# A change to a kernel

A Trainium2 kernel in raw Bass. Each change is traced through the code before it is run; then its result is given, and at the end why.

## The inputs

From the reference program:

~~~python
kernel_name = 'mk_hybrid_d2_jaxref_r8_3f3c28'
~~~

The reference program's inputs, by name, type and shape:

~~~text
L0_attn_a_x: float32 [4, 1024, 128]
L0_attn_a_W_in: float32 [128, 128]
L0_attn_a_b_in: float32 [128]
L0_attn_a_log_A: float32 [16, 8]
L0_attn_a_B_p: float32 [16, 8]
L0_attn_a_C_p: float32 [16, 8]
L0_attn_a_W_out: float32 [128, 128]
L0_attn_a_b_out: float32 [128]
L0_attn_a_gamma: float32 [128]
L0_attn_a_beta: float32 [128]
L0_attn_b_Wq: float32 [128, 128]
L0_attn_b_bq: float32 [128]
L0_attn_b_Wk: float32 [128, 128]
L0_attn_b_bk: float32 [128]
L0_attn_b_Wv: float32 [128, 128]
L0_attn_b_bv: float32 [128]
L0_ffn_gate: float32 [128, 8]
L0_ffn_experts_w1: float32 [8, 128, 512]
L0_ffn_experts_w2: float32 [8, 512, 128]
L0_ffn_experts_w3: float32 [8, 128, 512]
L1_attn_a_Wq: float32 [128, 128]
L1_attn_a_bq: float32 [128]
L1_attn_a_Wk: float32 [128, 128]
L1_attn_a_bk: float32 [128]
L1_attn_a_Wv: float32 [128, 128]
L1_attn_a_bv: float32 [128]
L1_attn_a_Wp: float32 [128, 128]
L1_attn_a_bp: float32 [128]
L1_attn_a_rel_bias_table: float32 [32, 16]
L1_attn_b_w_qkv: float32 [128, 3072]
L1_attn_b_w_out: float32 [1024, 128]
L1_attn_b_ln_g: float32 [128]
L1_attn_b_ln_b: float32 [128]
L1_attn_b_mem_beta: float32 [1, 16, 1, 1]
L1_ffn_w_router: float32 [128, 4]
L1_ffn_w_v: float32 [4, 128, 1024]
L1_ffn_w_proj: float32 [4, 512, 128]
~~~

## The kernel

This version passes the check below. Parts that the changes do not touch are left out, as marked.

~~~python
from contextlib import ExitStack
import concourse.bass as bass
from concourse import mybir
F32 = mybir.dt.float32
U32 = mybir.dt.uint32
I32 = mybir.dt.int32
ALU = mybir.AluOpType
ACT = mybir.ActivationFunctionType
AX_X = mybir.AxisListType.X
P = 128
BATCH, SEQ = 4, 1024
NT = BATCH * SEQ // P
# ... lines 13 to 19 left out
    def sb(self, name, shape, dt=F32):
        return self.ctx.enter_context(self.nc.sbuf_tensor(f"{self.prefix}_{name}", shape, dt))
    def ps(self, name, shape, dt=F32):
# ... lines 23 to 45 left out
def bl(ap, n):
    return ap.unsqueeze(2).to_broadcast([ap.shape[0], ap.shape[1], n])
# ... lines 48 to 51 left out
class Norm:
# ... lines 53 to 60 left out
    def dve_rstd(self, dve):
        dve.wait_ge(self.std_ready, 1)
        self.nc.vector.reciprocal(self.RS[:], self.std[:]).then_inc(self.rs_ready, 1)
        dve.wait_ge(self.rs_ready, 1)
    def dve_rows(self, c):
        for k in range(CT):
            n = c * CT + k
            last = self.nc.vector.tensor_scalar(self.xn[:, k, :], tile_of(self.g.X, n),
                                                tile_of(self.g.MV, n)[:, 0:1], self.RS[:, bass.ds(n, 1)],
                                                ALU.subtract, ALU.mult)
# ... lines 71 to 73 left out
        last = nc.vector.bn_stats(raw[:, k, :], tile_of(g.X, c * CT + k))
    ch.link(last)
    for k in range(CT):
        last = nc.vector.bn_aggr(g.mv4[:, k, :], raw[:, k, :])
    ch.link(last)
    return nc.vector.tensor_copy(g.MV[:, bass.ds(c * CT, CT), :], g.mv4[:])
def ssm_layer(nc, g, x, w_in_t, b_in, log_a, b_p, c_p, w_out_t, b_out, gamma, beta):
    with ExitStack() as ctx:
# ... lines 82 to 101 left out
        made, params_turned, params_ready, e_ready, setup = (s.sem(n) for n in ("made", "params_turned", "params_ready", "e_ready", "setup"))
# ... lines 103 to 110 left out
        with nc.Block() as block:
# ... lines 112 to 211 left out
            def _(pe):
# ... lines 213 to 224 left out
                def output_bias(c):
                    if c >= 2:
                        pe.wait_ge(z_ready, c - 1)
                    nc.tensor.matmul(ps_o[c % 2][:], g.ones[0:1, :], bc(brow[:], CT),
                                     start=True, stop=False, skip_group_check=True)
                def output(c):
                    pe.wait_ge(y_ready, c + 1)
                    for k in range(CT):
                        last = nc.tensor.matmul(ps_o[c % 2][:, k, :], y[:, c % 2, k * P:k * P + P], woc[:], start=False, stop=True,
                                                skip_group_check=True)
# ... lines 235 to 256 left out
            def _(dve):
# ... lines 258 to 266 left out
                def input_scale(k):
                    lo, hi = GROUPS[k][0] * CT, GROUPS[k][1] * CT
                    dve.wait_ge(std_in, k + 1)
                    nc.vector.reciprocal(RS[:, lo:hi], std[:, lo:hi]).then_inc(rs_in, 1)
                    dve.wait_ge(rs_in, k + 1)
                    nc.vector.scalar_tensor_tensor(NB[:, lo:hi], g.MV[:, lo:hi, 0], -1.0, RS[:, lo:hi], ALU.mult, ALU.mult).then_inc(nb_in, 1)
                def constants():
# ... lines 274 to 277 left out
                    nc.vector.reciprocal(cols[:, 4:5], cols[:, 7:8]).then_inc(setup, 1)
# ... lines 279 to 300 left out
                def output_scale(c):
# ... lines 302 to 304 left out
                    nc.vector.reciprocal(ro[:, c % 2, :], so[:, c % 2, :]).then_inc(ro_ready, 1)
# ... lines 306 to 351 left out
def expert_layer(nc, g, name, experts, top, weights, gate_w, up_of, down, result=None):
# ... lines 353 to 356 left out
    SLOTS = K + E - 1
# ... lines 358 to 362 left out
    with ExitStack() as ctx:
# ... lines 364 to 389 left out
        held, past_mid, tok, second, spare = (s.sb(n, [P, SLOTS]) for n in ("held", "past_mid", "tok", "second", "spare"))
# ... lines 391 to 401 left out
        ps = s.ps("ps", [P, 8, 512])
# ... lines 403 to 405 left out
        names = ("std_ready", "made", "steps_made", "later_ready", "ids_ready", "chain", "xn_ready", "xn_stored", "xn_turned", "xt_ready",
                 "gate_ready", "lg_ready", "lg_copied", "lg_turned", "hots_ready", "ranks_ready", "gap_ready", "ex_ready", "tiles_ready", "signs_ready", "halves_ready", "coded_ready", "summed", "sums_ready", "codes_ready", "experts_ready", "table_ready", "place_ready",
                 "up_copied", "x_turned", "xst_ready", "g_ready", "u_ready", "silu_ready", "hid_ready", "y_ready", "y_copied",
                 "first_added", "pool_first", "weighted", "x_ready", "x_added")
        S = {n: s.sem(n) for n in names}
# ... lines 411 to 422 left out
        with nc.Block() as block:
            @block.sync
            def _(sp):
# ... lines 426 to 435 left out
                if result is not None:
                    for c in range(NC_):
                        if pool_adds(c):
                            sp.wait_ge(S["x_ready"], c + 1 if top == 2 else c // 2 + 1)
# ... lines 440 to 444 left out
            def _(pool):
# ... lines 446 to 469 left out
                pool.sem_inc(S["made"], 1)
# ... lines 471 to 488 left out
                for c in range(NC_):
                    if pool_adds(c):
# ... lines 491 to 500 left out
                        nc.gpsimd.tensor_tensor(xc, xc, got[:, top - 1, c * CT:c * CT + CT, :], ALU.add).then_inc(S["x_ready"], 1)
# ... lines 502 to 560 left out
            def _(pe):
# ... lines 562 to 612 left out
                def up(n, first, bank):
                    for j in range(IB):
                        last = nc.tensor.matmul(ps[:, bank, j * P:j * P + P], up_w[:, n % WS, first + j * P:first + j * P + P], xst[:, n % 2, :], start=True, stop=True)
# ... lines 616 to 644 left out
            def _(dve):
                ch = Chain(dve, S["chain"])
                dve.wait_ge(S["std_ready"], 1)
                ch.link(nc.vector.reciprocal(rstd[:], std[:]))
                for c in range(NC_):
                    for t in range(c * CT, c * CT + CT):
                        last = nc.vector.tensor_scalar(xn[:, t, :], g.X[:, t, :], g.MV[:, t, 0:1], rstd[:, t:t + 1], ALU.subtract, ALU.mult)
# ... lines 652 to 656 left out
                for b in range(2):
                    dve.wait_ge(S["lg_turned"], b + 1)
                    half = slice(b * (NT // 2), b * (NT // 2) + NT // 2)
                    for r in range(top):
                        here = lg[:, half] if r else ps_l[:, half]
                        if r:
                            ch.link(nc.vector.scalar_tensor_tensor(lg[:, half], hot[:, 0, half], -3.0e38, ps_l[:, half], ALU.mult, ALU.add))
                        ch.link(nc.vector.tensor_reduce(best[:, r, half], here, AX_X, ALU.max))
                        ch.link(nc.vector.tensor_tensor(is_best[:, half], here, bl(best[:, r, half], E), ALU.is_equal))
                        ch.link(nc.vector.tensor_tensor(is_best[:, half], is_best[:, half], bc(countdown[:], NT // 2), ALU.mult))
                        ch.link(nc.vector.tensor_reduce(first[:, half], is_best[:, half], AX_X, ALU.max))
                        ch.link(nc.vector.tensor_tensor(hot[:, r, half], bc(countdown[:], NT // 2), bl(first[:, half], E), ALU.is_equal))
                if top == 2:
                    nc.vector.tensor_tensor(hots[:], hot[:, 0], hot[:, 1], ALU.add).then_inc(S["hots_ready"], 1)
                    nc.vector.tensor_tensor(wsum[:], best[:, 1], best[:, 0], ALU.subtract).then_inc(S["gap_ready"], 1)
# ... lines 672 to 679 left out
                ch.link(nc.vector.tensor_scalar(tiles[:], tiles[:], HALF, None, ALU.subtract))
                ch.link(nc.vector.tensor_tensor_scan(done[:], g.ones[:, 0:E], tiles[:], 0.0, ALU.mult, ALU.add))
                nc.vector.tensor_tensor(rank[:], upto[:], ps_rank, ALU.add)
                ch.link(nc.vector.scalar_tensor_tensor(start[:], done[:], -63.5 / P, tiles[:], ALU.add, ALU.subtract))
                ch.link(nc.vector.scalar_tensor_tensor(rank[:], bl(start[:], NT), float(P), rank[:], ALU.mult, ALU.add))
# ... lines 685 to 689 left out
                ch.link(nc.vector.tensor_scalar(tile_no[:], tile_no[:], HALF, None, ALU.subtract))
# ... lines 691 to 694 left out
                for k in range(K):
                    times = code_twice if by_vector(k) else code
                    nc.vector.tensor_scalar(coded[:, k, :], slot_hf[:], tile_all[:, k:k + 1], times[:, k % NT:k % NT + 1], ALU.is_equal, ALU.mult).then_inc(S["coded_ready"], 1)
                    if by_vector(k):
                        nc.vector.tensor_scalar(signs[:, k, :], col_id[:], rows_of[:, k:k + 1], 0.5, ALU.is_lt, ALU.subtract).then_inc(S["halves_ready"], 1)
                ch.link(nc.vector.tensor_tensor(past[:], bl(slot_id[0:1, :], E), bc(done[0:1], SLOTS), ALU.is_ge))
# ... lines 701 to 711 left out
                ch.link(nc.vector.scalar_tensor_tensor(tok[:], held[:], float(MID), past_mid[:], ALU.add, ALU.add))
                nc.vector.tensor_copy(token_at[:], tok[:]).then_inc(S["table_ready"], 1)
                ch.link(nc.vector.scalar_tensor_tensor(spare[:], held[:], 0.0, spare_row[:], ALU.is_equal, ALU.mult))
                if top == 2:
                    ch.link(nc.vector.tensor_scalar(second[:], codes[:, 1], 0.0, float(TOKENS), ALU.not_equal, ALU.mult))
                    ch.link(nc.vector.tensor_tensor(tok[:], tok[:], second[:], ALU.add))
                nc.vector.tensor_tensor(result_at[:], tok[:], spare[:], ALU.add).then_inc(S["place_ready"], 1)
                if top == 2:
                    dve.wait_ge(S["ex_ready"], 1)
                    ch.link(nc.vector.tensor_scalar_add(wsum[:], ex[:], 1.0))
                    ch.link(nc.vector.reciprocal(w_all[:, 0, :], wsum[:]))
# ... lines 723 to 750 left out
                def measure(c):
                    if pool_adds(c):
                        dve.wait_ge(S["x_ready"], c + 1 if top == 2 else c // 2 + 1)
# ... lines 754 to 768 left out
def landmark_layer(nc, g, wq, bq, wk, bk, wv, bv):
# ... lines 770 to 775 left out
    with ExitStack() as ctx:
# ... lines 777 to 792 left out
        loaded, made, spread = (s.sem(n) for n in ("loaded", "made", "spread"))
# ... lines 794 to 802 left out
        with nc.Block() as block:
# ... lines 804 to 809 left out
            def _(pool):
# ... lines 811 to 819 left out
                def row(n):
# ... lines 821 to 823 left out
                    last = nc.gpsimd.tensor_scalar(xn[:, c % 4, k, :], g.X[:, n, :], g.MV[:, n, 0:1], RS[:, n:n + 1], ALU.subtract, ALU.mult)
# ... lines 825 to 864 left out
            def _(pe):
# ... lines 866 to 879 left out
                def sum_tile(n):
                    b, t = n // TB, n % TB
                    bank = ps_sum[:, b % 2, :]
# ... lines 883 to 886 left out
                    nc.tensor.matmul(bank[:, 0:P], kk[:, n % 4, :], k3[:, n % 4, :], start=(t == 0), stop=(t == TB - 1), skip_group_check=True)
                    nc.tensor.matmul(bank[0:LM, P:2 * P], avg[:, WIN - PER * t:WIN - PER * t + LM], kk[:, n % 4, :],
                                     start=False, stop=(t == TB - 1), skip_group_check=True)
# ... lines 890 to 943 left out
            def _(dve):
                dve.wait_ge(std_ready, 1)
                nc.vector.reciprocal(RS[:], std[:]).then_inc(rstd_ready, 1)
                dve.wait_ge(rstd_ready, 1)
                for c in range(AHEAD):
                    for k in range(CT):
                        n = c * CT + k
                        last = nc.vector.tensor_scalar(xn[:, c, k, :], g.X[:, n, :], g.MV[:, n, 0:1], RS[:, n:n + 1], ALU.subtract, ALU.mult)
# ... lines 952 to 963 left out
                def weigh(n):
                    dve.wait_ge(exp_ready, n + 1)
                    nc.vector.reciprocal(rs[:, n, :], sums[:, n, :]).then_inc(rs_ready, 1)
# ... lines 967 to 1017 left out
def causal_layer(nc, g, wq, bq, wk, bk, wv, bv, wp, bp, table, wq_sw, bq_sw, wk_sw, bk_sw, rope, onehot):
    H, D = 16, 8
    TB = SEQ // P
    NP = 3
    KD = NP * NP * D
# ... lines 1023 to 1025 left out
    U = BATCH * NG
    SCALE = 1.0 / D ** 0.5
# ... lines 1028 to 1046 left out
    def halves_of(b):
        return [slice(0, CHUNK), slice(CHUNK, SEQ)] if b == 0 else [slice(0, SEQ)]
# ... lines 1049 to 1052 left out
    def walk(turn_x=idle, project=idle, split=idle, values=idle, turn_bias=idle, stack=idle, top=idle, join=idle, lower=idle,
# ... lines 1054 to 1088 left out
        for u in range(U):
            b, gr = u // NG, u % NG
            for bi in range(NB):
# ... lines 1092 to 1117 left out
                if b + 1 < BATCH:
# ... lines 1119 to 1133 left out
        turn_y(BATCH - 1, n + 1)
        out(BATCH - 1, n + 2)
    with ExitStack() as ctx:
# ... lines 1137 to 1153 left out
        vp = s.sb("vp", [P, 2, TB, H, D + 1])
# ... lines 1155 to 1167 left out
        ps = s.ps("ps", [P, 8, 512])
        dram_bias = nc.dram_tensor("scratch_bias", (H, 384), F32).ap()
        dram_toeplitz = nc.dram_tensor("scratch_toeplitz", (H, P, W2), F32).ap()
        dram_pieces = [nc.dram_tensor("scratch_q_piece", (2, NP, D, H, SEQ), BF).ap(), nc.dram_tensor("scratch_k_piece", (2, D, NP, H, SEQ), BF).ap()]
# ... lines 1172 to 1200 left out
        with nc.Block() as block:
            @block.sync
            def _(sp):
# ... lines 1204 to 1223 left out
                def stack(u):
# ... lines 1225 to 1229 left out
                    heads = slice(gr * G4, gr * G4 + G4)
                    q_rows = dram_pieces[0][b % 2].rearrange("a d h t -> (a d) h t")[:, heads]
                    k_rows = dram_pieces[1][b % 2].rearrange("d c h t -> (d c) h t")[:, heads]
                    sp.dma_start(stacks[0:KD, u % 3, 0], q_rows.unsqueeze(1).to_broadcast([NP * D, NP, G4, SEQ])).then_inc(stacks_loaded[u % 3], 16)
                    for a in range(NP):
                        sp.dma_start(stacks[a * NP * D:(a + 1) * NP * D, u % 3, 1], k_rows).then_inc(stacks_loaded[u % 3], 16)
# ... lines 1236 to 1248 left out
            def _(pool):
# ... lines 1250 to 1257 left out
                nc.gpsimd.memset(vp[:, :, :, :, D:D + 1], 1.0).then_inc(filled, 1)
# ... lines 1259 to 1262 left out
                def split(b, side):
# ... lines 1264 to 1273 left out
                    nc.gpsimd.tensor_tensor(full[:], full[:], piece[:, 0, :], ALU.subtract).then_inc(rest1, 1)
# ... lines 1275 to 1277 left out
                    nc.gpsimd.tensor_tensor(piece[:, 2, :], full[:], piece[:, 1, :], ALU.subtract).then_inc(piece3, 1)
                for b in range(BATCH):
                    if b:
                        pool.wait_ge(xt_ready, b)
                        for k in range(TB):
                            t = b * TB + k
                            last = nc.gpsimd.tensor_scalar(xn[:, k, :], g.X[:, t, :], g.MV[:, t, 0:1], norm_rs[:, t:t + 1], ALU.subtract, ALU.mult)
# ... lines 1285 to 1292 left out
            def _(act):
                nc.scalar.activation(norm_std[:], g.MV[:, :, 1], ACT.Sqrt, bias=g.eps[:, 0:1]).then_inc(std_ready, 1)
                def turn_bias(gr, n):
                    heads = slice(gr * G4 // 2, gr * G4 // 2 + G4 // 2)
# ... lines 1297 to 1319 left out
                def values(b, n):
                    act.wait_ge(slot_filled, n + 1)
                    nc.scalar.activation(vp[:, b % 2, :, :, 0:D], slot(n).rearrange("p a (t h d) -> p (a t) h d", t=CT, d=D), ACT.Copy).then_inc(vp_ready, 1)
# ... lines 1323 to 1351 left out
            def _(pe):
# ... lines 1353 to 1409 left out
                def scores(u, bi, j0):
# ... lines 1411 to 1419 left out
                    for j in range(j0, j0 + 2):
# ... lines 1421 to 1423 left out
                        last = nc.tensor.matmul(ps[:, tile_bank(i), lo - c0:hi - c0], stacks[:, u % 3, 1, j, kt * P:kt * P + P], stacks[:, u % 3, 0, j, lo:hi],
                                                start=True, stop=(lo == mid or by_vector(bi, j)), skip_group_check=True)
                        if lo < mid and not by_vector(bi, j):
                            for k in range(NP):
                                last = nc.tensor.matmul(ps[:, tile_bank(i), lo - c0:mid - c0], ident_bf[:], bias_kp[:, k, (u % NG * G4 + j) // 2, lo - kt * P:mid - kt * P],
                                                        start=False, stop=(k == NP - 1), skip_group_check=True)
                        last.then_inc(st_ready, 1)
                def products(u, bi):
# ... lines 1432 to 1440 left out
                    for j in range(G4):
                        i = u * NS + bi * G4 + j
                        pe.wait_ge(p_ready, i + 1)
                        nc.tensor.matmul(ps[32 * j:32 * j + D + 1, 7, lo - c0:hi - c0], vp[:, b % 2, kt, gr * G4 + j, :], pt[:, i % 8, lo - c0:hi - c0],
                                         start=(kt == 0), stop=(kt == 4 * q4 + 3), skip_group_check=True).then_inc(pv_done, 1)
# ... lines 1446 to 1468 left out
            def _(dve):
# ... lines 1470 to 1472 left out
                nc.vector.reciprocal(norm_rs[:], norm_std[:]).then_inc(rs_ready, 1)
                dve.wait_ge(rs_ready, 1)
                def turn_x(b, n):
                    if b == 0:
                        for t in range(TB):
                            last = nc.vector.tensor_scalar(xn[:, t, :], g.X[:, t, :], g.MV[:, t, 0:1], norm_rs[:, t:t + 1], ALU.subtract, ALU.mult)
# ... lines 1479 to 1506 left out
                def split(b, side, part):
                    if b:
                        return
                    for h, cols in enumerate(halves_of(b)):
                        if part == 1:
                            dve.wait_ge(piece1, pieces_made(b, side, h))
                            nc.vector.tensor_tensor(full[:, cols], full[:, cols], piece[:, 0, cols], ALU.subtract).then_inc(rest1, 1)
                        if part == 3:
                            dve.wait_ge(piece2, pieces_made(b, side, h))
                            dve.wait_ge(rest1, pieces_made(b, side, h))
                            nc.vector.tensor_tensor(piece[:, 2, cols], full[:, cols], piece[:, 1, cols], ALU.subtract).then_inc(piece3, 1)
# ... lines 1518 to 1521 left out
                def turn_bias(gr, n):
                    heads = slice(gr * G4 // 2, gr * G4 // 2 + G4 // 2)
                    turned = slot_row(n).rearrange("p (h r w) -> p r h w", r=2, w=W2)
                    dve.wait_ge(bias_copied, 2 * gr + 2)
                    nc.vector.tensor_tensor(bias_rest[:, gr], turned[:, 0], bias_kp[:, 0, heads], ALU.subtract).then_inc(bias_rest1, 1)
# ... lines 1527 to 1529 left out
                    nc.vector.tensor_tensor(bias_kp[:, 2, heads], bias_rest[:, gr], bias_kp[:, 1, heads], ALU.subtract).then_inc(bias_split, 1)
# ... lines 1531 to 1560 left out
                def lower(u, n):
# ... lines 1562 to 1566 left out
                    ch.mark(nc.vector.scalar_tensor_tensor(m_rest[:], turned, -1.0, m_piece[:, 0, :], ALU.mult, ALU.subtract))
# ... lines 1568 to 1570 left out
                    nc.vector.tensor_tensor(m_piece[:, 2, :], m_rest[:], m_piece[:, 1, :], ALU.subtract).then_inc(mp_ready, 1)
                def gather_y(u, n):
# ... lines 1573 to 1576 left out
                    turned = slot_row(n).rearrange("p (t j d) -> p t j d", t=TB, j=G4)
                    ch.link(nc.vector.reciprocal(yrs[:], turned[:, :, :, D]))
                    nc.vector.tensor_tensor(yy[:, :, gr * G4 * D:gr * G4 * D + G4 * D].rearrange("p t (j d) -> p t j d", d=D),
                                            turned[:, :, :, 0:D], yrs[:].unsqueeze(3).to_broadcast([P, TB, G4, D]), ALU.mult).then_inc(yy_ready, 1)
                    dve.wait_ge(yy_ready, u + 1)
                    dve.sem_inc(slot_free[n % 2], 1)
                def out(b, n):
                    dve.wait_ge(slot_filled, n + 1)
                    dve.wait_ge(x_biased, b + 1)
                    xb = g.X[:, b * TB:b * TB + TB, :]
                    nc.vector.tensor_tensor(xb, slot_row(n).rearrange("p (t d) -> p t d", t=TB), xb, ALU.add).then_inc(x_added, 1)
                    dve.wait_ge(x_added, b + 1)
                    dve.sem_inc(slot_free[n % 2], 1)
                    if b == BATCH - 1:
                        for k in range(TB + 1):
                            row_stats(b, k)
                def row_stats(b, k):
                    if k < TB:
                        nc.vector.bn_stats(raw[:, k, :], g.X[:, b * TB + k, :]).then_inc(stats_made, 1)
                    if 1 <= k <= TB:
                        dve.wait_ge(stats_made, b * TB + k)
                        nc.vector.bn_aggr(g.MV[:, b * TB + k - 1, :], raw[:, k - 1, :])
                walk(turn_x=turn_x, project=project, split=split, top=top, values=values, turn_bias=turn_bias, join=join, lower=lower, scores=scores, gather_y=gather_y, out=out, row_stats=row_stats)
        s.clear()
def memory_layer(nc, g, wq, wk, wv, w_out, ln_g, ln_b, mem_beta, rope):
    H, D, SEG = 16, 64, 32
    W = SEQ // SEG
    QH = 4
    NQ = H // QH
# ... lines 1606 to 1612 stand in the diff
    GROUP = 4 * NQ
    with ExitStack() as ctx:
        s = Scope(nc, ctx, "im")
        norm = Norm(nc, g, s)
        w2 = s.sb("w2", [P, 2, H // 2, P])
        wv_s = s.sb("wv", [P, H * D])
        wo = s.sb("wo", [P, H // 2, P])
        lncol = s.sb("lncol", [P, 2])
        cs = s.sb("cs", [P, 2, SEG])
        mask = s.sb("mask", [P, PB, SEG])
        gate = s.sb("gate", [P, 3, H])
        xn = s.sb("xn2", [P, 2, CT, P])
        XT = s.sb("xt_all", [P, W, BATCH * SEG])
        ee, rr, below = s.sb("ee", [P, 4 * P]), s.sb("rr", [P, 4 * P]), s.sb("below", [P, 4 * P])
        t1, t2, mates = s.sb("t1", [P, 4 * P]), s.sb("t2", [P, 2, 4 * P]), s.sb("mates", [P, 2, 4 * P])
# ... lines 1628 to 1633 stand in the diff
        s1 = s.sb("s1", [P, QH, SEG])
        pe_, pn, pt = s.sb("pe_", [P, QH, SEG]), s.sb("pn", [P, QH, SEG]), s.sb("pt", [P, QH, SEG])
        pt_e = s.sb("pt_e", [P, 2, QH, BATCH, SEG])
        own, share, own_g = s.sb("own", [P, BATCH, SEG]), s.sb("share", [P, H]), s.sb("own_g", [P, NQ, QH, BATCH, SEG])
        nm, sm, rs = s.sb("nm", [P, QH]), s.sb("sm", [P, 2, QH]), s.sb("rs", [P, QH])
        m1 = s.sb("m1", [P, 2, QH, D])
        oT = s.sb("ot", [P, 2, H // 2, BATCH, 4, SEG])
        raw = s.sb("raw", [P, BATCH, 6])
        ps = s.ps("ps", [P, 8, 512])
        b_qk, b_lift = ps[:, 2, :], ps[:, 3, :]
        b_up = ps[:, UP:UP + BATCH, 0:PB * E1]
        b_ot = ps[:, UP:UP + PB, OT:OT + P]
        b_out = ps[:, UP + 2:UP + 4, OT:OT + 2 * P].rearrange("p c (d f) -> p c d f", f=P)
# ... lines 1647 to 1655 stand in the diff
            return ap.rearrange("p (e k) d -> p e k d", e=2)
        def over(ap, n):
# ... lines 1658 to 1664 stand in the diff
        parts = [(i, PB * q) for i in range(W // 4) for q in range(NQ)]
        products, added_in, stats_in = {}, {}, {}
        for p, (i, first) in enumerate(parts):
            for b in range(BATCH):
                slot = GROUP * (i + 1) + 4 + (2 * first + b) // (1 if i < W // 4 - 2 else 2)
                if i == W // 4 - 1:
                    slot = N + 1 + first // PB
                products.setdefault(slot, []).append((p, b))
            added_in[slot + 1] = p
            if p % NQ == NQ - 1 and i < W // 4 - 1:
                for b in range(BATCH):
                    stats_in[slot + 2 + b] = (i, b)
        adds_by = [sum(at <= k for at in added_in) for k in range(N + 7)]
        def idle(*_):
            pass
        with nc.Block() as block:
            @block.sync
            def _(sp):
                sp.dma_start(lncol[:, 0:1], ln_g.rearrange("(p a) -> p a", a=1)).then_inc(S["rows_loaded"], 16)
                sp.dma_start(lncol[:, 1:2], ln_b.rearrange("(p a) -> p a", a=1)).then_inc(S["rows_loaded"], 16)
                sp.dma_start(gate[:, 0, :], mem_beta.rearrange("a h b c -> (a h b c)").partition_broadcast(P)).then_inc(S["gate_loaded"], 16)
                for i, m in enumerate((wq, wk)):
                    sp.dma_start(w2[:, i], m.rearrange("d (n f) -> d n f", f=P)).then_inc(S["loaded"], 16)
                sp.dma_start(cs[:], rope).then_inc(S["loaded"], 16)
                sp.dma_start(wv_s[:], wv).then_inc(S["loaded"], 16)
                sp.dma_start(wo[:], w_out.rearrange("(n f) d -> f n d", f=P)).then_inc(S["loaded"], 16)
                for k in range(N):
                    sp.wait_ge(S["t2_ready"], k + 1)
                    if k >= 2:
# ... lines 1694 to 1699 stand in the diff
                for b in range(BATCH):
                    pool.wait_ge(S["made"], b + 1)
                    nc.gpsimd.affine_select(out=mask[32 * b:32 * b + 32], in_=mask[32 * b:32 * b + 32], compare_op=ALU.is_ge, fill=-1.0e30,
                                            base=0, pattern=[[0, PB], [-1, SEG]], channel_multiplier=1).then_inc(S["made"], 1)
                pool.wait_ge(S["made"], 5)
                nc.gpsimd.memset(mem[:], 0.0).then_inc(S["made"], 1)
                pool.wait_ge(S["made"], 6)
                nc.gpsimd.memset(mem[:, :, :, :, D:E1], 1.0e-6).then_inc(S["made"], 1)
                pool.wait_ge(S["made"], 7)
                nc.gpsimd.memset(uu[:, :, :, D:E1], -1.0).then_inc(S["made"], 1)
                pool.wait_ge(S["made"], 8)
                nc.gpsimd.memset(own[:], 0.0).then_inc(S["made"], 1)
                for b in range(BATCH):
# ... lines 1713 to 1718 stand in the diff
                        shape = [P, PB, BATCH, SEG]
                        gated = nc.gpsimd.tensor_tensor(own_g[:, q, e * PB:e * PB + PB], own[:].unsqueeze(1).to_broadcast(shape),
                                                        share[:, q * QH + e:q * QH + QH:2].unsqueeze(2).unsqueeze(3).to_broadcast(shape), ALU.mult)
                gated.then_inc(S["own_gated"], 1)
                pool.wait_ge(S["own_gated"], 1)
                def spread(j):
                    pool.wait_ge(S["pt_ready"], j + 1)
                    if j >= 2:
                        pool.wait_ge(S["weighed"], j - 1)
                    shape = [P, QH, BATCH, SEG]
                    nc.gpsimd.tensor_tensor(pt_e[:, j % 2], pt[:].unsqueeze(2).to_broadcast(shape), own_g[:, j % NQ], ALU.mult).then_inc(S["pte_ready"], 1)
                def rotate(k):
                    if k >= 2:
                        pool.wait_ge(S["scored"], k - 1)
                    pool.wait_ge(S["ab_used"], k + 1)
                    pool.wait_ge(mates_ready[k % 2], 32 * (k // 2 + 1))
                    nc.gpsimd.tensor_tensor(rope_qk[:, k % 2].rearrange("p a b -> p (a b)"), t1[:], mates[:, k % 2, :], ALU.subtract).then_inc(S["rope_ready"], 1)
                def features(k):
                    pool.wait_ge(S["below_exp"], k + 1)
                    if k >= 3:
                        pool.wait_ge(S["recalled"], k - 2)
                    nc.gpsimd.tensor_tensor(el[:, k % 3].rearrange("p a b -> p (a b)"), ee[:], rr[:], ALU.add).then_inc(S["el_ready"], 1)
                for k in range(N + 3):
                    if k < N:
                        features(k)
                    if 0 <= k - 3 < N:
                        spread(k - 3)
                    if k < N:
                        rotate(k)
            @block.scalar
            def _(act):
                norm.act_std(act)
                act.wait_ge(S["rows_loaded"], 32)
                for c in range(2 * BATCH):
                    b, h = c // 2, c % 2
                    act.wait_ge(S["turned"], c + 1)
                    nc.scalar.activation(XT[:, h * 16:h * 16 + 16, b * SEG:b * SEG + SEG], ps[:, 2 + c % 2, :].rearrange("p (w t) -> p w t", t=SEG), ACT.Identity,
                                         scale=lncol[:, 0:1], bias=lncol[:, 1:2]).then_inc(S["xt_ready"], 1)
                act.wait_ge(S["gate_loaded"], 16)
                nc.scalar.activation(gate[:, 1, :], gate[:, 0, :], ACT.Exp, scale=-1.0)
                nc.scalar.activation(gate[:, 2, :], gate[:, 0, :], ACT.Exp).then_inc(S["g_ready"], 1)
                def copy_out(j):
                    act.wait_ge(S["weighed"], j + 1)
                    w, q = j // NQ, j % NQ
                    if j >= 2 * GROUP and j % GROUP == 0:
                        act.wait_ge(S["out_ready"], 4 * NQ * (j // GROUP - 1))
                    nc.scalar.activation(oT[:, w // 4 % 2, q * PB:q * PB + PB, :, w % 4, :], b_ot.rearrange("p n (b t) -> p n b t", t=SEG), ACT.Copy).then_inc(S["ot_copied"], 1)
# ... lines 1766 to 1770 left out
                    nc.scalar.activation(rr[:], b_qk, ACT.Relu).then_inc(S["er_ready"], 1)
                    act.wait_ge(S["below_ready"], k + 1)
                    nc.scalar.activation(ee[:], below[:], ACT.Exp, scale=-1.0).then_inc(S["below_exp"], 1)
                def recall(j):
                    act.wait_ge(S["nm_ready"], j + 1)
                    if j:
                        act.wait_ge(S["pn_ready"], j)
                    for h in range(QH):
                        last = nc.scalar.activation(pe_[:, h, :], s1[:, h, :], ACT.Exp, bias=nm[:, h:h + 1], accum_out=sm[:, j % 2, h:h + 1])
                    last.then_inc(S["p_ready"], 1)
                def lift_out(k):
                    act.wait_ge(S["lift_ready"], k + 1)
                    if k >= NQ:
                        act.wait_ge(S["weighed"], k - NQ + 1)
                    nc.scalar.activation(lift[:, k % NQ].rearrange("p a b -> p (a b)"), b_lift, ACT.Copy).then_inc(S["lifted"], 1)
                for k in range(-1, N + 5):
                    if 0 <= k - 4 < N:
                        copy_out(k - 4)
                    if 0 <= k < N:
                        lift_out(k)
                    if k + 1 < N:
                        features(k + 1)
                    if 0 <= k - 2 < N:
                        recall(k - 2)
            @block.tensor
            def _(pe):
                def for_heads(fn):
                    for blk in range(PB):
                        for b in range(BATCH):
# ... lines 1800 to 1805 stand in the diff
                    if j:
                        pe.wait_ge(S["m1_ready"], j)
                    for_heads(lambda half, bank, blk, b, tok: nc.tensor.matmul(ps[tok, bank, SC + blk * SEG:SC + blk * SEG + SEG], rope_qk[half, r, blk, tok], rope_qk[half, r, PB + blk, tok],
                                                                               start=True, stop=True, skip_group_check=True)).then_inc(S["scored"], 1)
                def weigh(j):
                    pe.wait_ge(S["m1_ready"], j + 1)
                    if LEARNED:
                        pe.wait_ge(S["mem_ready"], min(j + 1, LEARNED))
                    if j:
                        pe.wait_ge(S["ot_copied"], j)
                    pe.wait_ge(S["pte_ready"], j + 1)
                    for n in range(PB):
                        nc.tensor.matmul(ps[:, UP + n, OT:OT + P], m1[:, j % 2, 2 * n:2 * n + 2, :].rearrange("p h d -> p (h d)"), g.ident[:], start=True, stop=False, skip_group_check=True)
                    for n in range(PB):
                        for e in range(2):
                            last = nc.tensor.matmul(ps[D * e:D * e + D, UP + n, OT:OT + P], values_of(j)[:, 2 * n + e, :], pt_e[:, j % 2, PB * e + n].rearrange("p b t -> p (b t)"),
                                                    start=False, stop=True, skip_group_check=True)
                    last.then_inc(S["weighed"], 1)
# ... lines 1824 to 1836 stand in the diff
                        pe.wait_ge(S["lifted"], k)
                    nc.tensor.matmul(b_lift[:, 0:QH * D], XT[:, k // NQ, :], wv_s[:, q * QH * D:(q + 1) * QH * D], start=True, stop=True)
                def project(k):
                    q = k % NQ
                    if k:
                        pe.wait_ge(S["ab_used"], k)
                        pe.wait_ge(S["er_ready"], k)
                    x = XT[:, k // NQ, :]
                    for i in range(2):
                        for n in range(PB):
                            c = (i * PB + n) * P
                            last = nc.tensor.matmul(b_qk[:, c:c + P], w2[:, i, q * PB + n, :], x, start=True, stop=True)
                    last.then_inc(S["proj_ready"], 1)
                def product(k, p, b):
                    i, first = parts[p]
                    pe.wait_ge(S["ot_copied"], GROUP * i + 3 * NQ + first // PB + 1)
                    pe.wait_ge(S["mem_ready"], min(k - 3, LEARNED))
                    if p:
                        pe.wait_ge(S["x_ready"], p)
                    for f in range(first, first + PB):
                        last = nc.tensor.matmul(b_out[:, b // 2, b % 2, :], oT[:, i % 2, f, b].rearrange("p s t -> p (s t)"), wo[:, f, :], start=(f == first), stop=(f == first + PB - 1))
                    last.then_inc(S["out_ready"], 1)
                def learn(j):
                    r = j % 2
                    pe.wait_ge(S["u_ready"], j + 1)
                    pe.wait_ge(S["lifted"], j + 1)
                    if j:
                        pe.wait_ge(S["mem_ready"], j)
                        pe.wait_ge(S["ot_copied"], j)
                    if adds_by[j + 3]:
                        pe.wait_ge(S["x_ready"], adds_by[j + 3])
                    keys = lift[:, j % NQ, 1].rearrange("p (n f) -> p n f", f=P)
                    for blk in range(PB):
                        for parity in range(2):
# ... lines 1871 to 1877 stand in the diff
                    pe.wait_ge(S["el_ready"], k + 1)
# ... lines 1879 to 1885 stand in the diff
                        pe.wait_ge(S["xt_ready"], c - 1)
                    for n in range(CT):
                        last = nc.tensor.transpose(ps[:, 2 + c % 2, n * P:n * P + P], xn[:, c % 2, n, :], g.ident[:])
                    last.then_inc(S["turned"], 1)
                pe.wait_ge(S["xt_ready"], 2 * BATCH)
                pe.wait_ge(S["loaded"], 80)
                for k in range(-1, N + 5):
                    if 0 <= k - 2 < N:
                        score(k - 2)
                        prev(k - 2)
                    if 0 <= k < N:
                        lift_values(k)
                    if 0 <= k - 4 < N:
                        weigh(k - 4)
                    if 0 <= k - 2 < N:
                        num(k - 2)
                    if 0 <= k < N:
                        lift_keys(k)
                    if k + 1 < N:
                        project(k + 1)
                    for p, b in products.get(k, ()):
                        product(k, p, b)
                    if 0 <= k - 3 < LEARNED:
                        learn(k - 3)
            @block.vector
            def _(dve):
                norm.dve_rstd(dve)
                for c in range(2 * BATCH):
                    if c >= 2:
                        dve.wait_ge(S["turned"], c - 1)
                    for n in range(CT):
                        t = c * CT + n
# ... lines 1918 to 1924 stand in the diff
                dve.wait_ge(S["loaded"], 80)
                seg = lambda ap: ap.rearrange("p (n t) -> p n t", t=SEG)
                tab = lambda i: bc(cs[:, i, :], 4 * P // SEG)
                def remember(j):
                    dve.wait_ge(S["upd_ready"], j + 1)
                    m = mem[:, j % NQ].rearrange("p b k e -> p b (k e)")
                    nc.vector.tensor_tensor(m, m, b_up, ALU.subtract).then_inc(S["mem_ready"], 1)
                def sines(k):
                    dve.wait_ge(S["er_ready"], k + 1)
                    if k >= 2:
                        dve.wait_ge(mates_ready[k % 2], 32 * (k // 2))
                    nc.vector.tensor_tensor(seg(t2[:, k % 2, :]), seg(b_qk), tab(1), ALU.mult).then_inc(S["t2_ready"], 1)
                def cosines(k):
                    if k:
                        dve.wait_ge(S["rope_ready"], k)
                    nc.vector.tensor_tensor(seg(t1[:]), seg(b_qk), tab(0), ALU.mult).then_inc(S["ab_used"], 1)
                def shares(j):
                    dve.wait_ge(S["p_ready"], j + 1)
                    nc.vector.reciprocal(rs[:], sm[:, j % 2]).then_inc(S["rsum_ready"], 1)
                def scale_p(j):
                    dve.wait_ge(S["rsum_ready"], j + 1)
                    nc.vector.tensor_tensor(pn[:], pe_[:], bl(rs[:], SEG), ALU.mult).then_inc(S["pn_ready"], 1)
                def turn_p(j):
                    dve.wait_ge(S["pn_ready"], j + 1)
                    if j:
                        dve.wait_ge(S["pte_ready"], j)
                    nc.vector.transpose(pt[:].rearrange("p a b -> p (a b)"), pn[:].rearrange("p a b -> p (a b)")).then_inc(S["pt_ready"], 1)
                def recall(j):
                    q, r = j % NQ, j % 2
# ... lines 1954 to 1978 stand in the diff
                    if p:
                        dve.wait_ge(S["x_ready"], p)
                    rows = g.X[:, tile:NT:SEQ // P, :].rearrange("p (c d) f -> p c d f", c=2)
                    nc.vector.tensor_tensor(rows, rows, b_out, ALU.add).then_inc(S["x_ready"], 1)
                def row_stats(i, b):
                    dve.wait_ge(S["x_ready"], NQ * (i + 1))
                    nc.vector.bn_stats(raw[:, b, :], g.X[:, i + b * (SEQ // P), :]).then_inc(S["stats"], 1)
                def row_sums(i, b):
                    dve.wait_ge(S["stats"], BATCH * i + b + 1)
                    nc.vector.bn_aggr(g.MV[:, i + b * (SEQ // P), :], raw[:, b, :])
                for k in range(N + 6):
                    if 0 <= k - 4 < LEARNED:
                        remember(k - 4)
                    if k < N:
                        sines(k)
                    if k < N:
                        cosines(k)
                    if 0 <= k - 3 < N:
                        shares(k - 3)
                    if 0 <= k - 3 < N:
                        scale_p(k - 3)
                        turn_p(k - 3)
                    if k in added_in:
                        add(added_in[k])
                    if k - 1 in stats_in:
                        row_sums(*stats_in[k - 1])
                    if k in stats_in:
                        row_stats(*stats_in[k])
                    if 0 <= k - 2 < N:
                        recall(k - 2)
                for b in range(BATCH):
                    row_stats(W // 4 - 1, b)
                for b in range(BATCH):
# ... lines 2012 to 2015 left out
def build(nc, a, out):
    with ExitStack() as ctx:
# ... lines 2018 to 2024 left out
        E0, E1 = a["L0_ffn_gate"].shape[1], a["L1_ffn_w_router"].shape[1]
# ... lines 2026 to 2028 left out
        gate = s0.sb("gate", [P, E0])
        g.weights_loaded = s.sem("weights_loaded")
        def load_weights(sp):
            for dst, src in ((gate[:], a["L0_ffn_gate"]), (w13[:, :, 0:512], a["L0_ffn_experts_w1"].rearrange("e h i -> h e i")),
# ... lines 2033 to 2037 left out
        def place_later_weights():
            s1 = Scope(nc, later_weights, "w1")
            wv, wp, router = (s1.sb(n, sh) for n, sh in (("wv", [P, E1, 1024]), ("wproj", [P, E1, 4, P]), ("router", [P, E1])))
# ... lines 2041 to 2047 left out
        def l0_experts(name):
            expert_layer(nc, g, name, E0, 2, 16 * 4, gate, lambda e: tile_of(w13, e), lambda e, j: tile_of(w2[:, :, j, :], e))
        def l1_experts(name, result=None):
            wv, wp, router = later["wv"], later["wp"], later["router"]
            expert_layer(nc, g, name, E1, 1, 16 * 7, router, lambda e: tile_of(wv, e), lambda e, j: tile_of(wp[:, :, j, :], e), result)
# ... lines 2053 to 2068 left out
def shape_constants():
    import math
    import numpy as np
    T, D = 1024, 8
    inv = (1.0 / 10000.0 ** (np.arange(0, D, 2, dtype=np.float32) / D)).astype(np.float32)
# ... lines 2074 to 2121 left out
~~~

## The check

Each version is built for the chip and then run in the instruction-level simulator with its race detector on. The run must end, and the outputs must be finite and agree with the reference within bounds. A version can fail by a data race, a semaphore race, a deadlock, NaN or inf, wrong values, a read of memory that it has not written, or a refusal by the build. The simulator fills memory that was never written with NaN and refuses most reads of bytes that still belong to an earlier tile.

## Change 1, to the kernel above

~~~diff
--- before.py
+++ after.py
@@ -1606,7 +1606,7 @@
     PB = QH // 2
     SCALE = D ** -0.5
     E1 = D + 1
-    PR, NU, SC = 0, PB * E1, 2 * PB * E1
+    SC = 2 * PB * E1
     UP, OT = 4, 192
     N = W * NQ
     LEARNED = N - NQ
@@ -1628,6 +1628,7 @@
         rope_qk = s.sb("rope_qk", [P, 2, 2 * PB, P])
         el = s.sb("el", [P, 3, 2 * PB, P])
         mem = s.sb("mem", [P, NQ, BATCH, PB, E1])
+        mem_by = s.sb("mem_by", [P, NQ, 2, BATCH, PB, E1])
         lift = s.sb("lift", [P, NQ, 2, QH * D])
         uu = s.sb("uu", [P, 2, QH, E1])
         rd, dn = s.sb("rd", [P, QH]), s.sb("dn", [P, QH])
@@ -1647,9 +1648,10 @@
         names = ("rows_loaded", "gate_loaded", "loaded", "made", "g_ready", "setup", "xn_ready", "turned", "xt_ready", "proj_ready", "t2_ready", "mates_even", "mates_odd",
                  "ab_used", "below_ready", "er_ready", "below_exp", "el_ready", "rope_ready", "lift_ready", "lifted", "scored", "recalled", "s1_ready", "rd_ready", "nm_ready",
                  "u_ready", "den_ready", "dn_ready", "m1_ready", "p_ready", "share_ready", "own_gated", "rsum_ready", "pn_ready", "pt_ready", "pte_ready",
-                 "upd_ready", "mem_ready", "weighed", "ot_copied", "out_ready", "x_ready", "stats")
+                 "upd_ready", "mem_ready", "placed_even", "placed_odd", "weighed", "ot_copied", "out_ready", "x_ready", "stats")
         S = {n: s.sem(n) for n in names}
         mates_ready = (S["mates_even"], S["mates_odd"])
+        placed = (S["placed_even"], S["placed_odd"])
         def both_banks(first, width):
             return ps[:, 0:2, first:first + width]
         def pairs(ap):
@@ -1658,7 +1660,7 @@
             return ap.rearrange("p (e k) -> p e k", e=2).unsqueeze(3).to_broadcast([P, 2, PB, n])
         def sorted_heads(ap):
             return ap.rearrange("p (k e) d -> p e k d", e=2)
-        prev_view, num_view = (both_banks(c, PB * E1).rearrange("p e (k d) -> p e k d", k=PB) for c in (PR, NU))
+        prev_view, num_view = (ps[:, bank, 0:QH * E1].rearrange("p (h d) -> p h d", d=E1) for bank in range(2))
         score_view = both_banks(SC, PB * SEG)
         def values_of(j):
             return lift[:, j % NQ, 0].rearrange("p (h d) -> p h d", h=QH)
@@ -1694,6 +1696,12 @@
                         sp.wait_ge(S["rope_ready"], k - 1)
                     for odd in range(2):
                         sp.dma_start(mates[1 - odd:P:2, k % 2, :], t2[odd:P:2, k % 2, :]).then_inc(mates_ready[k % 2], 16)
+                    if 0 <= k - 4 < N - NQ:
+                        j = k - 4
+                        sp.wait_ge(S["mem_ready"], j + 1)
+                        for e in range(2):
+                            half = slice(D * e, D * e + D)
+                            sp.dma_start(mem_by[half, j % NQ, e], mem[half, j % NQ]).then_inc(placed[j % 2], 16)
             @block.gpsimd
             def _(pool):
                 nc.gpsimd.memset(mask[:], 0.0).then_inc(S["made"], 1)
@@ -1713,6 +1721,11 @@
                     pool.wait_ge(S["made"], 9 + b)
                     nc.gpsimd.memset(own[SEG * b:SEG * b + SEG, b, :], 1.0).then_inc(S["made"], 1)
                 pool.wait_ge(S["made"], 13)
+                nc.gpsimd.memset(mem_by[:], 0.0).then_inc(S["made"], 1)
+                pool.wait_ge(S["made"], 14)
+                for e in range(2):
+                    nc.gpsimd.memset(mem_by[D * e:D * e + D, :, e, :, :, D:E1], 1.0e-6).then_inc(S["made"], 1)
+                pool.wait_ge(S["made"], 16)
                 pool.wait_ge(S["share_ready"], 1)
                 for q in range(NQ):
                     for e in range(2):
@@ -1800,6 +1813,11 @@
                             for parity in range(2):
                                 last = fn(slice(D * parity, D * parity + D), parity, blk, b, slice(SEG * b, SEG * b + SEG))
                     return last
+                def for_pairs(fn):
+                    for blk in range(PB):
+                        for b in range(BATCH):
+                            last = fn(blk, b, slice(SEG * b, SEG * b + SEG))
+                    return last
                 def score(j):
                     r = j % 2
                     pe.wait_ge(S["rope_ready"], j + 1)
@@ -1824,13 +1842,13 @@
                 def prev(j):
                     q, r = j % NQ, j % 3
                     if j >= NQ:
-                        pe.wait_ge(S["mem_ready"], j - NQ + 1)
-                    for_heads(lambda half, bank, blk, b, tok: nc.tensor.matmul(ps[tok, bank, PR + blk * E1:PR + blk * E1 + E1], el[half, r, PB + blk, tok], mem[half, q, b, blk, :],
-                                                                               start=True, stop=True, skip_group_check=True))
+                        pe.wait_ge(placed[j % 2], 32 * ((j - NQ) // 2 + 1))
+                    for_pairs(lambda blk, b, tok: nc.tensor.matmul(ps[tok, 0, blk * 2 * E1:blk * 2 * E1 + 2 * E1], el[:, r, PB + blk, tok], mem_by[:, q, :, b, blk, :],
+                                                                   start=True, stop=True, skip_group_check=True))
                 def num(j):
                     q, r = j % NQ, j % 3
-                    for_heads(lambda half, bank, blk, b, tok: nc.tensor.matmul(ps[tok, bank, NU + blk * E1:NU + blk * E1 + E1], el[half, r, blk, tok], mem[half, q, b, blk, :],
-                                                                               start=True, stop=True, skip_group_check=True)).then_inc(S["recalled"], 1)
+                    for_pairs(lambda blk, b, tok: nc.tensor.matmul(ps[tok, 1, blk * 2 * E1:blk * 2 * E1 + 2 * E1], el[:, r, blk, tok], mem_by[:, q, :, b, blk, :],
+                                                                   start=True, stop=True, skip_group_check=True)).then_inc(S["recalled"], 1)
                 def lift_values(k):
                     q = k % NQ
                     if k:
@@ -1871,7 +1889,7 @@
                             half = slice(D * parity, D * parity + D)
                             for b in range(BATCH):
                                 tok = slice(SEG * b, SEG * b + SEG)
-                                last = nc.tensor.matmul(b_up[half, b, blk * E1:blk * E1 + E1], keys[tok, blk, half], uu[tok, r, PB * parity + blk, :],
+                                last = nc.tensor.matmul(b_up[half, b, blk * E1:blk * E1 + E1], keys[tok, blk, half], uu[tok, r, 2 * blk + parity, :],
                                                         start=True, stop=True, skip_group_check=True)
                     last.then_inc(S["upd_ready"], 1)
                 def lift_keys(k):
@@ -1879,7 +1897,7 @@
                     for n in range(PB):
                         last = nc.tensor.transpose(b_lift[:, QH * D + n * P:QH * D + n * P + P], el[:, k % 3, PB + n, :], g.ident[:])
                     last.then_inc(S["lift_ready"], 1)
-                pe.wait_ge(S["made"], 13)
+                pe.wait_ge(S["made"], 16)
                 for c in range(2 * BATCH):
                     pe.wait_ge(S["xn_ready"], c + 1)
                     if c >= 2:
@@ -1918,7 +1936,7 @@
                         last = nc.vector.tensor_scalar(xn[:, c % 2, n, :], g.X[:, t, :], g.MV[:, t, 0:1], norm.RS[:, t:t + 1], ALU.subtract, ALU.mult)
                     last.then_inc(S["xn_ready"], 1)
                 dve.wait_ge(S["g_ready"], 1)
-                dve.wait_ge(S["made"], 13)
+                dve.wait_ge(S["made"], 16)
                 nc.vector.tensor_scalar_add(gate[:, 1:3, :], gate[:, 1:3, :], 1.0).then_inc(S["setup"], 1)
                 dve.wait_ge(S["setup"], 1)
                 nc.vector.reciprocal(share[:], gate[:, 2, :]).then_inc(S["share_ready"], 1)
@@ -1954,25 +1972,23 @@
                     dve.wait_ge(S["recalled"], j + 1)
                     nc.vector.scalar_tensor_tensor(s1[:].rearrange("p (e k) t -> p e (k t)", e=2), score_view, SCALE, bc(mask[:].rearrange("p k t -> p (k t)"), 2),
                                                    ALU.mult, ALU.add).then_inc(S["s1_ready"], 1)
-                    nc.vector.reciprocal(rd[:].rearrange("p (e k) -> p e k", e=2), prev_view[:, :, :, D]).then_inc(S["rd_ready"], 1)
+                    nc.vector.reciprocal(rd[:], prev_view[:, :, D]).then_inc(S["rd_ready"], 1)
                     dve.wait_ge(S["s1_ready"], j + 1)
                     nc.vector.tensor_reduce(nm[:], s1[:], AX_X, ALU.max, negate=True).then_inc(S["nm_ready"], 1)
                     dve.wait_ge(S["rd_ready"], j + 1)
-                    nc.vector.scalar_tensor_tensor(dn[:].rearrange("p (e k) -> p e k", e=2), num_view[:, :, :, D], 1.0e-6,
-                                                   gate[:, 1, q * QH:q * QH + QH].rearrange("p (k e) -> p e k", e=2), ALU.add, ALU.mult).then_inc(S["den_ready"], 1)
+                    nc.vector.scalar_tensor_tensor(dn[:], num_view[:, :, D], 1.0e-6, gate[:, 1, q * QH:q * QH + QH], ALU.add, ALU.mult).then_inc(S["den_ready"], 1)
                     dve.wait_ge(S["lifted"], j + 1)
                     if 2 <= j < LEARNED:
                         dve.wait_ge(S["upd_ready"], j - 1)
                     for h in range(QH):
-                        e, n = h // PB, h % PB
-                        last = nc.vector.scalar_tensor_tensor(uu[:, r, h, 0:D], prev_view[:, e, n, 0:D], rd[:, h:h + 1], values_of(j)[:, 2 * n + e, :], ALU.mult, ALU.subtract)
+                        last = nc.vector.scalar_tensor_tensor(uu[:, r, h, 0:D], prev_view[:, h, 0:D], rd[:, h:h + 1], values_of(j)[:, h, :], ALU.mult, ALU.subtract)
                     last.then_inc(S["u_ready"], 1)
                     dve.wait_ge(S["den_ready"], j + 1)
                     nc.vector.reciprocal(dn[:], dn[:]).then_inc(S["dn_ready"], 1)
                     dve.wait_ge(S["dn_ready"], j + 1)
                     if j >= 2:
                         dve.wait_ge(S["weighed"], j - 1)
-                    nc.vector.tensor_tensor(sorted_heads(m1[:, r]), num_view[:, :, :, 0:D], over(dn[:], D), ALU.mult).then_inc(S["m1_ready"], 1)
+                    nc.vector.tensor_tensor(m1[:, r], num_view[:, :, 0:D], bl(dn[:], D), ALU.mult).then_inc(S["m1_ready"], 1)
                 def add(p):
                     tile = parts[p][0]
                     dve.wait_ge(S["out_ready"], BATCH * (p + 1))
~~~

### Trace

1. Hunks in order.
 - `SC = 2 * PB * E1` stays 260; `PR` and `NU` go.
 - New `mem_by` [P, 4, 2, 4, 2, 65] fp32, 16640 bytes per partition.
 - New semaphores `placed_even`, `placed_odd`.
 - `prev_view` becomes bank 0, columns 0 to 259; `num_view` becomes bank 1, same columns.
 - SP copies `mem[half, j % NQ]` to `mem_by`, with two DMAs of +16 on `placed[j % 2]`.
 - Pool fills `mem_by`; `made` ends at 16 rather than 13, and the PE and DVE waits follow.
 - `prev` and `num` contract 128 partitions through `for_pairs`; `prev` waits on `placed`.
 - `learn` indexes `uu` by `2 * blk + parity`; `recall` uses natural head order.

2. Count of `made`: mask 1, four `affine_select` 5, `mem` 6 and 7, `uu` 8, `own` 9, four more 13, `mem_by` 14, two column fills 16. The second fill of the loop is on other partitions than the first, and both follow `pool.wait_ge(S["made"], 14)`. PE waits 16 before any `prev`. Pool needs nothing from PE to get there, so this closes.

3. Contents of `mem_by`. Is the off-diagonal half zero? Partitions 0:64 with e=0 and partitions 64:128 with e=1 receive 1e-6 in column 64; everything else is 0.0. The DMA writes the same diagonal halves, 2·65·4 elements per partition on both sides. A K=128 product against [64+64] keys therefore yields head e=0 from the lower half and e=1 from the upper. Values agree with the old two-half form.

4. Head order. `for_pairs` writes columns `blk*130 + e*65`, so h = 2·blk + e. `values_of(j)[:, h, :]` is natural, previously `2 * n + e`. `gate[:, 1, q*QH:...]` is natural. `uu` is written by h and read by `2 * blk + parity`. `m1` was written through `sorted_heads`, meaning natural in memory, and `weigh` still reads `2 * n:2 * n + 2`. The order is consistent everywhere printed.

5. PSUM extents. Bank 0 and bank 1 hold columns 0:260, then scores at 260:324; `OT` lies in banks 4 and up. Each matmul writes 130 columns in one bank, at partitions 32b. Is there overlap with DVE reads? `score(j)` waits `m1_ready` ≥ j first, and the `m1` product is the last DVE reader of both banks for j-1. `prev` and `num` follow it on PE, whose matmuls complete in order. DVE starts after `recalled`. No conflict here. The `uu` and `m1` operations each take one PSUM input.

6. Deadlock on SP: at trip k it waits `mem_ready` ≥ k-3. DVE trip k runs `remember(k - 4)` before `sines(k)`, and SP has already waited `t2_ready` ≥ k+1. The new SP wait is always already met, so no cycle arises from it. DMAs cover j = 0 to N-5, and `prev` of 4 to N-1 needs exactly those.

7. Write-after-read on `mem_by`: the copy j' overwrites slot j'%4 last read by `num(j')`. PE runs `num(j')` at k=j'+2 and `learn(j')` at k=j'+3; `upd_ready`, `remember`, `mem_ready` and the SP wait chain after it. Ordered. Write-after-read on `mem`: `remember(j'+4)` depends on `prev(j'+4)`, which waits for the copy of j'. Ordered too, provided that wait really means copy j' has landed.

8. That proviso is the next question. `prev(j)` waits `placed[j % 2]` ≥ `32 * ((j - NQ) // 2 + 1)`. For j=4 that is `placed_even` ≥ 32, meant for copy 0. Copy 2 also increments `placed_even`. Can copy 2 be issued before PE passes that wait?
 - SP issues copy 2 at k=6, after `t2_ready` ≥ 7, `rope_ready` ≥ 5 and `mem_ready` ≥ 3.
 - `mem_ready` 3 is `remember(2)`, at DVE k=6, from `learn(2)`, at PE k=5. `prev(4)` stands at PE k=6, later.
 - `rope_ready` 5 is `rotate(4)`, which needs `scored` ≥ 3 and mates of trip 4. `score(2)` is PE k=4.
 - `t2_ready` 7 is `sines(6)`, needing `er_ready` 7, from `project(6)` at PE k=5, and mates of trip 4.
 - DVE's preceding `recall(3)` needs `recalled` 4, which is `num(3)` at PE k=5. `prev(3)` waits on no copy at all, since j < NQ.
None of these passes `prev(4)`'s wait.

9. Does an earlier DMA completion carry copy 0? Copy 0 is issued at SP k=4 behind the mates DMAs of trip 4. SP at k=6 requires mates of trip 4 complete, which were issued before copy 0. Mates of trip 5 are not required by k=6: `rotate(5)` is not in the chain. In any case the Trainium skill's "DMA: Bandwidth & Descriptors" page says completion is not FIFO per issuing engine, so queue position alone does not show that copy 0 has landed.

10. Middle trip, j'=20. `prev(24)` waits `placed_even` ≥ 32·11 = 352. Copy 22 is issued at SP k=26 after `mem_ready` ≥ 23, from `learn(22)` at PE k=25; `prev(24)` is PE k=26. The same gap holds for every steady trip. Each copy adds 32 in sixteen-step pieces, so copies 20 and 22 can be in flight together on one semaphore; pieces of copy 22 can fill the count to 352 while part of copy 20 is missing. The same DMA page warns of just this: two DMAs in flight sharing a semaphore let the wait pass before the earlier has landed. At the last trip, j'=N-6 and copy N-4 does not exist, so the gap ends there.

11. Contrast with `mates_ready`, also by parity: SP's `rope_ready` ≥ k-1 means `rotate(k-2)` has already passed its wait for mates k-2 before trip k issues. The `placed` copies have no such backward wait, and two parities separate only adjacent copies.

12. Space: the layer's printed tensors total near 149 KB after growth, plus `g.X` of 16 KB. Whether later weights are resident is in left-out lines, so the total cannot be formed.

13. Operand shape: `mem_by[:, q, :, b, blk, :]` is [128, 2, 65] against an output of 130 flat columns. Element counts agree; the step between e blocks is 520 elements, an ordinary free step. The printed lines show no rule against it.

14. Weighing. Arithmetic, head order, fill counts and PSUM hold. The fault found is the unordered increments of copy j'+2 against the wait for copy j' on one `placed` semaphore, present by structure on every steady trip. A stale read of `mem_by` would follow from it, but only on an unlucky schedule. The forecast is a semaphore race; if the detector treats the spacing as sufficient, the version would pass.

Verdict before the run: it fails with a semaphore race (chance of passing: 24 in 100).

### Result

The version failed with a semaphore race.

~~~text
SemaphoreRace: SP (I-29919) increments semaphore 143:im_placed_even from 32 to 48 and is not ordered after PE (I-34642)'s wait for it >= 32, which can be met by SP (I-29905) (incremented it to 16), SP (I-29906) (incremented it to 32) and also by SP (I-29906) (incremented it to 32) and this update: on hardware the wait may pass after either.
~~~

## Trying a fix

Step 10 found this fault. `im_placed_even` from 32 to 48 is the first DMA of copy 2; I-29905 and I-29906 are copy 0's pair, and PE's wait for 32 is `prev(4)`. The repair is one semaphore per slot, making the next sharer copy j+4.

~~~diff
--- before.py
+++ after.py
@@ -1649,8 +1649,8 @@
                  "ab_used", "below_ready", "er_ready", "below_exp", "el_ready", "rope_ready", "lift_ready", "lifted", "scored", "recalled", "s1_ready", "rd_ready", "nm_ready",
                  "u_ready", "den_ready", "dn_ready", "m1_ready", "p_ready", "share_ready", "own_gated", "rsum_ready", "pn_ready", "pt_ready", "pte_ready",
-                 "upd_ready", "mem_ready", "placed_even", "placed_odd", "weighed", "ot_copied", "out_ready", "x_ready", "stats")
+                 "upd_ready", "mem_ready", "placed_0", "placed_1", "placed_2", "placed_3", "weighed", "ot_copied", "out_ready", "x_ready", "stats")
         S = {n: s.sem(n) for n in names}
         mates_ready = (S["mates_even"], S["mates_odd"])
-        placed = (S["placed_even"], S["placed_odd"])
+        placed = (S["placed_0"], S["placed_1"], S["placed_2"], S["placed_3"])
         def both_banks(first, width):
             return ps[:, 0:2, first:first + width]
@@ -1702,5 +1702,5 @@
                         for e in range(2):
                             half = slice(D * e, D * e + D)
-                            sp.dma_start(mem_by[half, j % NQ, e], mem[half, j % NQ]).then_inc(placed[j % 2], 16)
+                            sp.dma_start(mem_by[half, j % NQ, e], mem[half, j % NQ]).then_inc(placed[j % NQ], 16)
             @block.gpsimd
             def _(pool):
@@ -1843,5 +1843,5 @@
                     q, r = j % NQ, j % 3
                     if j >= NQ:
-                        pe.wait_ge(placed[j % 2], 32 * ((j - NQ) // 2 + 1))
+                        pe.wait_ge(placed[j % NQ], 32 * (j // NQ))
                     for_pairs(lambda blk, b, tok: nc.tensor.matmul(ps[tok, 0, blk * 2 * E1:blk * 2 * E1 + 2 * E1], el[:, r, PB + blk, tok], mem_by[:, q, :, b, blk, :],
                                                                    start=True, stop=True, skip_group_check=True))
~~~

Copy j+4 follows `mem_ready` ≥ j+5, hence `remember(j + 4)`, `learn(j + 4)` and, before it on PE, the wait of `prev(j + 4)` for copy j. So every later increment on a slot's semaphore is ordered after that wait. Slot j % 4 receives 32 per copy, so `32 * (j // NQ)` is exact. The risks are two more semaphores and a second fault in the new 128-row products hidden so far; both look small. Chance of passing: 88 in 100.

The patched version passed the check.

The run confirms the build, the waits and the outputs of the patched version in the simulator; it was not run on a chip. The patch cures the fault: copy j+4 already stands behind the wait of `prev(j + 4)`, so no wait is added and no overlap given up. It costs two semaphores, and the 128-row products stay. `mates_ready` needs no mending, as step 11 shows.

## Why change 1 failed

A DMA's increment that a wait for other DMAs' increments did not count is safe only when it is ordered after the wait, or after the increments that the wait counted. Copy 2 had neither order: its waits reach back on PE only to trip 5, before the wait of `prev(4)`, and SP never waited for copy 0. Before the change `prev` waited on `mem_ready`, which only `remember` on DVE raises, by one each in order.

The DMA page of the Trainium skill reports stale data on trn2 when two DMAs in flight share a semaphore. A chip could therefore read stale `mem_by` in `prev`, on an unlucky schedule; not run.

The trace in hindsight. Steps 8 to 10 decided it, and they hold. Recounted, the values hold too: 32 for j=4, 352 for j=24 (eleven even copies, 0 to 20), 149352 bytes for the printed tensors with CT at 4, and a `made` total of 16. Step 5 words one reason wrongly: the `m1` product reads only bank 1 through `num_view`, and the last DVE readers of bank 0 are the `uu` operations ahead of it on the same in-order queue, so the order it needs still holds. The space sum of step 12 leaves open what the left-out lines allocate, and the `er_ready` link of step 8 passes through partly left-out lines. The patched version settles the build, space, head order and fills for the simulator, since it changes only the semaphores.

To carry over. When DMA copies into rotating slots share completion semaphores, check that the next copy on the same semaphore is ordered after the consumer's wait for the earlier one, or after the completion increments which that wait counts; parity suffices where either order exists.
